# A change to a kernel

A Trainium2 kernel in raw Bass. Each change is traced through the code before it is run; then its result is given, and at the end why.

## The inputs

The reference program's inputs, by name, type and shape:

~~~text
x: float32 [4, 1024, 512]
cond_1024: float32 [4, 512]
L0_cond_ln_g: float32 [512]
L0_cond_ln_b: float32 [512]
L0_cond_Wg: float32 [512, 512]
L0_cond_bg: float32 [512]
L0_cond_Wb: float32 [512, 512]
L0_cond_bb: float32 [512]
L0_cond_Wqkv: float32 [1536, 512]
L0_cond_bqkv: float32 [1536]
L0_cond_Wp: float32 [512, 512]
L0_cond_bp: float32 [512]
L0_cond_W1: float32 [2048, 512]
L0_cond_b1: float32 [2048]
L0_cond_W2: float32 [512, 2048]
L0_cond_b2: float32 [512]
~~~

## The kernel

This version passes the check below. Parts that the changes do not touch are left out, as marked.

~~~python
from contextlib import ExitStack
import concourse.bass as bass
from concourse import mybir
ALU = mybir.AluOpType
ACT = mybir.ActivationFunctionType
AX = mybir.AxisListType
F32 = mybir.dt.float32
FR = mybir.dt.float32r
F16 = mybir.dt.float16
# ... lines 10 to 43 stand in the diff
    H = D // HD
    DC = D // 128
    NV = B * H
    NT = B * N // 128
    ITERS = NV // 4
    PAIRS = NT // 2
    LEAD = N // 256 + 1
    QW = N // 4
    ROOT = float(D) ** 0.5
    SLOTS = 8
    LAST_TILES = PAIRS - LEAD
    FIRST_OUTS = H // 4
    END = ITERS - FIRST_OUTS
# ... lines 57 to 59 left out
    v_d = nc.dram_tensor("v_scratch", [NV, 128, N // 128, HD], F32, kind="Internal").ap()
# ... lines 61 to 64 left out
    att_heads = att_d.rearrange("b (h d) (e n) -> (b h) e d n", d=HD, e=4)
# ... lines 66 to 68 left out
    qk_heads = qk_d.rearrange("w b (h d) n -> w (b h) d n", d=HD)
    qk_pairs = qk_d.rearrange("w b (c p) (t n) -> w b t p c n", p=128, n=256)
    v_tiles = v_d.rearrange("(b h) p t c -> b t p h c", b=B)
    with ExitStack() as ctx:
        def sb(name, shape, dt=F32):
            return ctx.enter_context(nc.sbuf_tensor(name, shape, dt))
        def sem(name):
            return ctx.enter_context(nc.semaphore(name))
        ps_st = ctx.enter_context(nc.psum_tensor("ps_st", [128, 3, 512], F32))
        ps_a = ctx.enter_context(nc.psum_tensor("ps_a", [128, 2, 512], F32))
        ps_o = ctx.enter_context(nc.psum_tensor("ps_o", [128, 512], F32))
        ps_s = ctx.enter_context(nc.psum_tensor("ps_s", [128, 512], F32))
        ps_w = ctx.enter_context(nc.psum_tensor("ps_w", [128, 512], F32))
# ... lines 82 to 95 left out
        p32 = sb("p32", [128, SLOTS, 1024])
        root_s = sb("root_s", [128, HD])
# ... lines 98 to 104 left out
        h_tile = sb("h_tile", [128, 2, D])
# ... lines 106 to 156 left out
        pv_done = sem("pv_done")
        pair_added = sem("pair_added")
        sum_done = sem("sum_done")
# ... lines 160 to 165 left out
        gq_in = sem("gq_in")
        ln_stat = sem("ln_stat")
        ln_pool = sem("ln_pool")
# ... lines 169 to 221 left out
        LATE_HIGH_STEP = {4: 0, 5: 1}
# ... lines 223 to 227 left out
        ONE = 1
# ... lines 229 to 231 left out
        def need(eng, semaphore, value):
            if not isinstance(value, int) or value > 0:
                eng.wait_ge(semaphore, value)
# ... lines 235 to 240 left out
        p_rows = p32[:].rearrange("p a (b n) -> p (a b) n", n=512)
# ... lines 242 to 255 left out
        def ring_items(k):
            if k < 4:
                return [(2 * k, 1, 8 + 2 * k), (2 * k + 1, 1, 9 + 2 * k)]
            items = {4: [(8, 2, 0), (9, 2, 1), (10, 1, 16)], 5: [(11, 2, 2), (12, 2, 3)],
                     6: [(13, 2, 4), (14, 2, 5)], 7: [(15, 2, 6), (16, 2, 7)]}
            return items[k]
        def ring_uses(i, s, k, last):
            uses = []
            for pos, ahead, item in ring_items(k):
                if last and s + ahead > 3:
                    continue
                gone = 2 if last and s == 2 and item == 16 else 0
                uses.append((i + (s + ahead) // 4, (s + ahead) % 4, item,
                             A_LEAD + 17 * (4 * i + s) + pos - gone, (A_LEAD + 17 * s + pos) % 2))
            return uses
        def evacuated(stages, step):
# ... lines 272 to 277 stand in the diff
        def bank_of(fill, lead):
            return LEAD_BANK[fill] if lead else ps_w[:]
        def qk_slot(fill, part, lead):
            if lead and fill > 3:
                return p32[:, fill - 2, part * 512:(part + 1) * 512].bitcast(FR)
            return qkT_s[:, fill % 2, part, :]
        FIN_BANK = [ps_st[:, 0, :], ps_st[:, 1, :], ps_st[:, 2, :], ps_a[:, 0, :], ps_a[:, 1, :], ps_w[:], ps_s[:], ps_o[:]]
# ... lines 285 to 287 left out
        def _(sp):
# ... lines 289 to 295 left out
            for slot, row in ((1, ln_g), (2, ln_b), (3, bg), (4, bb)):
                sp.dma_start(small4[slot], row.rearrange("(a d) -> a d", a=1).to_broadcast([4, D])
# ... lines 298 to 316 left out
            def at_tile(tiles, T):
                per = N // 128
                part = tiles[bass.ds(T // per, 1), bass.ds(T % per, 1)]
# ... lines 320 to 334 left out
            def wait_pairs(pairs):
                for s in range(2):
                    sp.wait_ge(qk_out[s], 64 * pairs + ONE)
                    sp.wait_ge(v_out[s], 16 * pairs + ONE)
# ... lines 339 to 353 left out
            def store_att(v, s):
                slot = s % 2
                sp.wait_ge(o_taken, v + 1)
                for e in range(4):
                    sp.dma_start(att_heads[bass.ds(v, 1), e].rearrange("v d n -> (v d) n"),
                                 o_stage[HD * e:HD * e + HD, slot, 0:QW]).then_inc(att_out[slot], 16)
            def store_sums(v, s):
                slot = s % 2
                sp.wait_ge(s_taken, v + 1)
                for e in range(4):
                    sp.dma_start(sum_t[HD * e:HD * e + HD, s, :], o_stage[HD * e:HD * e + 1, slot, QW:2 * QW]
                                 ).then_inc(att_out[slot], 16)
# ... lines 366 to 380 left out
            def load_residual(pair, a):
                sp.wait_ge(out_summed, 2 * pair + ONE)
# ... lines 383 to 388 left out
            def load_pre(t):
# ... lines 390 to 395 left out
                if t == 0:
                    sp.wait_ge(rcp_out, 16 * LAST + ONE)
# ... lines 398 to 405 left out
            def store_fin(v, s):
                slot = s % 2
                sp.wait_ge(end_normed, s + 1)
                for e in range(4):
                    sp.dma_start(fin_t[HD * s:HD * s + HD, e * QW:(e + 1) * QW], o_stage[HD * e:HD * e + HD, slot, 0:QW]
                                 ).then_inc(att_out[slot], 16)
# ... lines 412 to 426 left out
            for s in range(2):
                sp.wait_ge(qk_out[s], 64 * (LEAD - 1) + ONE)
# ... lines 429 to 437 left out
            for a in range(2):
                sp.wait_ge(v_out[a], 16 * (LEAD - 1) + ONE)
# ... lines 440 to 446 left out
            def iteration(i, tiles, norms, outs, first=False, last=False, gather=False):
                pair = i - FIRST_OUTS
                for s in range(4):
                    u = 4 * i + s
                    for k in range(8):
                        step = 8 * s + k
                        if step == 0:
# ... lines 454 to 458 left out
                            wait_pairs(i + LEAD if tiles else PAIRS)
# ... lines 460 to 482 left out
                        if last and step == 5:
                            sp.wait_ge(out_pool, 10 * pair + ONE)
# ... lines 485 to 489 left out
                        if outs and step == OUT_LOAD_STEP and not last:
                            sp.wait_ge(out_pool, 10 * pair + ONE)
                            load_gain(go_s, go_in, pair)
                            sp.wait_ge(rcp_out, 16 * i + ONE)
# ... lines 494 to 512 left out
            for half in range(2):
                sp.wait_ge(fin_normed, half + 1)
                for e in range(2):
                    sp.dma_start(fin_t[3 * HD:4 * HD, e * QW + half * 128:e * QW + half * 128 + 128],
                                 o_stage[HD * e:HD * e + HD, 1, half * 128:half * 128 + 128]).then_inc(fin_in[half], 16)
# ... lines 518 to 525 left out
        def _(pe):
            f_ident = ident[:]
            def split_product(dst, left, right, count=range(12)):
                for n in count:
                    c, (lp, rp) = n // 3, SPLIT[n % 3]
                    mm = pe.matmul(dst, left[:, lp, c, :], right[:, rp, c, :], start=(n == 0), stop=(n == 11))
                return mm
            pe.wait_ge(id_ready, 1)
            for c in range(len(chunks)):
# ... lines 535 to 541 left out
                for d in range(DC):
                    mm = pe.transpose(bank[:, d * 128:(d + 1) * 128], raw_slot[c % 8][:, d * 128:(d + 1) * 128], f_ident)
                mm.then_inc(w_turned, 1)
                if c == NG - 1:
                    pe.wait_ge(s_small, 80)
                    for d in range(DC):
                        mm = pe.transpose(ps_w[:, d * 4:d * 4 + 4], small4[0][:, d * 128:(d + 1) * 128], f_ident[0:4, 0:4])
                    mm.then_inc(cond_turned, 1)
                    pe.wait_ge(cond_ready, 1)
                    for m in range(2):
                        for d in range(DC):
                            mm = pe.matmul(ps_a[0:4, m, :], condT[:, d, :],
                                           modT[:, m * DC + d, :], start=(d == 0), stop=(d == DC - 1))
                    mm.then_inc(mod_ready, 1)
            def stage(pair, fill, part, lead=False, lo=0, hi=6):
                bank = bank_of(fill, lead)
                if part == 0 and lo == 0:
                    before = LEAD_BEFORE[fill] if lead else fill - 1
                    pe.wait_ge(tile_ev, 8 * pair + before + 1 + PAIR_BEFORE)
                if fill < 2:
                    pe.wait_ge(ln_pool, 8 * pair + 4 * fill + 4)
                    for d in range(DC):
                        mm = pe.transpose(bank[:, d * 128:(d + 1) * 128], h_tile[:, fill, d * 128:(d + 1) * 128], f_ident)
                    mm.then_inc(tile_mm, 1)
# ... lines 566 to 568 left out
                if fill < 6:
                    w, chunk = (fill - 2) // 2, 2 * (fill % 2) + part
                    for n in range(2 * lo, 2 * hi):
                        d, (lp, rp) = n // 3, SPLIT[n % 3]
                        mm = pe.matmul(bank[:, part * 256:(part + 1) * 256],
                                       wqkv_s[:, lp, w, d, chunk * 128:(chunk + 1) * 128], hT_s[:, rp, d, :],
                                       start=(n == 0), stop=(n == 11))
                else:
                    tokens = slice((fill - 6) * 128, (fill - 5) * 128)
                    mm = split_product(bank, hT_s[:, :, :, tokens], wqkv_s[:, :, 2], range(6 * part + lo, 6 * part + hi))
                if part == 1 and hi == 6:
                    mm.then_inc(tile_mm, 1)
            def out_part(pair, a, part, lo=0, hi=6):
                P = 2 * pair + a
                if part == 0 and lo == 0:
                    pe.wait_ge(out_lo, P + 1 + OUT_BEFORE)
                    pe.wait_ge(out_summed, P + ONE)
                mm = split_product(ps_w[:], oT_s[:, a], wp_s[:], range(6 * part + lo, 6 * part + hi))
                if part == 1 and hi == 6:
                    mm.then_inc(out_projected, 1)
            def a_item(g, s, item, m, parity):
                v = 4 * g + s
                need(pe, a_used, m - 1)
# ... lines 592 to 600 left out
            def turned_scores(g, s, k, e):
# ... lines 602 to 606 left out
                need(pe, exp_done, 64 * g + 16 * s + ST_AFTER[2 * k + e] + 1)
                pe.matmul(ps_st[:, ST_BANK[2 * k + e], :], k_stack[0:98, s, k * 128:(k + 1) * 128],
                          q_stack[0:98, s, e * 512:(e + 1) * 512], start=True, stop=True).then_inc(st_ready, 1)
            def weighted(g, s, k):
                v = 4 * g + s
                if k == 0:
                    pe.wait_ge(v_in[s], 16 * g + 16)
                    if isinstance(g, int) and (g, s) == (0, 0):
                        pe.wait_ge(tile_ev, 8 * LEAD + PAIR_BEFORE)
                    need(pe, o_taken, v)
                if k % 2 == 0:
                    pe.wait_ge(exp_done, 64 * g + 16 * s + 2 * k + 4)
                for e in range(4):
                    mm = pe.matmul(ps_o[HD * e:HD * e + HD, 0:QW], v_head[:, s, k, :], p32[:, k, e * QW:(e + 1) * QW],
                                   start=(k == 0), stop=(k == 7))
                if k % 2:
                    mm.then_inc(pv_done, 1)
            def pair_sums(g, s, j):
                v = 4 * g + s
                if j == 0:
# ... lines 627 to 633 stand in the diff
                v = 4 * g + s
                if j == 0:
                    pe.wait_ge(s_taken, v)
                for k in (2 * j, 2 * j + 1):
                    for e in range(4):
                        mm = pe.matmul(ps_s[HD * e:HD * e + HD, 0:QW], root_s[:], p32[:, k, e * QW:(e + 1) * QW],
                                       start=(k == 0), stop=(k == 7))
                mm.then_inc(sum_done, 1)
            def fin_part(n):
# ... lines 643 to 645 left out
                for m, (left, rp) in enumerate(((fin_high, 0), (fin_high, 1), (fin_low, 0))):
                    mm = pe.matmul(FIN_BANK[n], left[:, rows], wp_s[:, rp, DC - 1, :], start=False, stop=(m == 2))
                mm.then_inc(fin_projected, 1)
            def pre_part(t):
                pe.wait_ge(pre_low, t + 1)
                if t == 0:
                    pe.wait_ge(out_summed, 2 * END + ONE)
                else:
                    pe.wait_ge(pre_added, t)
                for n in range(9):
                    c, (lp, rp) = n // 3, SPLIT[n % 3]
                    mm = pe.matmul(ps_w[:], oT_s[:, t % 2, lp, c, :], wp_s[:, rp, c, :], start=(n == 0), stop=(n == 8))
                mm.then_inc(pre_projected, 1)
# ... lines 659 to 661 left out
            with pe.Fori(0, LEAD - 1) as p:
# ... lines 663 to 667 left out
            for step in range(LEAD_STEPS):
                for m in range(*LEAD_SPAN.get(step, (0, 0))):
# ... lines 670 to 675 left out
            def iteration(i, tiles, outs, first=False, last=False, turning=False):
                pair = i - FIRST_OUTS
                for s in range(4):
                    for k in range(8):
                        step = 8 * s + k
                        uses = ring_uses(i, s, k, last)
                        def project(at):
                            if last:
                                if at == "end" and step in LATE_MM_STEP:
                                    for part in range(2):
                                        out_part(pair, LATE_MM_STEP[step], part)
# ... lines 687 to 693 stand in the diff
                                    stage(i + LEAD, fill, part, lo=lo, hi=hi)
                                elif fill >= 8 and outs:
                                    if (fill, part, lo) == (8, 0, 0):
                                        pe.wait_ge(tile_ev, 8 * (i + LEAD + 1 if tiles else PAIRS) + PAIR_BEFORE)
                                    out_part(pair, fill - 8, part, lo=lo, hi=hi)
                        project("start")
# ... lines 700 to 702 left out
                        if last and (s, k) == (3, 7):
                            after = None
                        if after:
                            turned_scores(*after, 0)
                        project("mid")
                        for use in uses[1:2]:
# ... lines 709 to 729 stand in the diff
                                    slab_sums(i, s, j)
# ... lines 731 to 740 stand in the diff
            iteration(0, True, False, first=True)
            with pe.Fori(1, FIRST_OUTS) as i:
                iteration(i, True, False)
            with pe.Fori(FIRST_OUTS, LAST_TILES - 1) as i:
                iteration(i, True, True)
            iteration(LAST_TILES - 1, True, True)
            iteration(LAST_TILES, False, True, turning=True)
            with pe.Fori(LAST_TILES + 1, ITERS - 1) as i:
                iteration(i, False, True)
            iteration(ITERS - 1, False, True, last=True)
            for k in range(6, 8):
                weighted(ITERS - 1, 3, k)
# ... lines 753 to 767 left out
        def _(act):
# ... lines 769 to 782 left out
            def tile_high(pair, fill, lead=False):
# ... lines 784 to 790 left out
                act.wait_ge(qk_out[half], 64 * pair + (0 if lead else 32 * w) + ONE)
# ... lines 792 to 799 left out
            def take_out(v, s, end=False):
                act.wait_ge(pv_done, 4 * v + 4)
                if not (isinstance(v, int) and v < 2):
                    act.wait_ge(att_out[s % 2], ATT_LAST if end else 128 * (v // 2))
                nc.scalar.activation(o_stage[:, s % 2, 0:QW], ps_o[:, 0:QW], ACT.Copy).then_inc(o_taken, 1)
            def take_sums(v, s):
                act.wait_ge(sum_done, 4 * v + 4)
                nc.scalar.activation(o_stage[:, s % 2, QW:2 * QW], ps_s[:, 0:QW], ACT.Copy).then_inc(s_taken, 1)
            def pre_split(t):
                act.wait_ge(pre_normed, t + 1)
                if t < 2:
                    act.wait_ge(out_projected, 2 * LATE + t + 1 + OUT_BEFORE)
                else:
                    act.wait_ge(pre_projected, t - 1)
# ... lines 814 to 824 stand in the diff
                tile_high(0, a, lead=True)
            with act.Fori(0, LEAD - 1) as p:
                for fill in range(2, 6):
                    tile_high(p, fill, lead=True)
                for a in range(2):
# ... lines 830 to 832 left out
            def iteration(i, tiles, outs, first=False, last=False, turning=False):
                pair = i - FIRST_OUTS
                for step in range(32):
                    s, k = step // 8, step % 8
                    fill = TAKEN_AT.get(step) if tiles else None
                    if first and step == 2:
                        for half in range(2):
                            act.wait_ge(qk_out[half], 64 * LEAD + ONE)
                    if fill in (0, 1):
                        tile_high(i + LEAD, fill)
                    paired = tiles or (turning and s == 0)
                    exps(i, step, paired)
                    if k == 2 and not (first and s == 0):
                        take_out(4 * i + s - 1, (s + 3) % 4, end=last and s == 3)
                    if k == (6 if paired else 2) and not (first and s == 0):
# ... lines 848 to 854 stand in the diff
                        pre_split(PRE_HIGH_STEP[step])
            iteration(0, True, False, first=True)
            with act.Fori(1, FIRST_OUTS) as i:
                iteration(i, True, False)
            with act.Fori(FIRST_OUTS, LAST_TILES - 1) as i:
                iteration(i, True, True)
            iteration(LAST_TILES - 1, True, True)
            iteration(LAST_TILES, False, True, turning=True)
            with act.Fori(LAST_TILES + 1, ITERS - 1) as i:
                iteration(i, False, True)
            iteration(ITERS - 1, False, True, last=True)
            for half in range(2):
                act.wait_ge(fin_normed, half + 1)
                for e in range(2, 4):
                    nc.scalar.dma_start(fin_t[3 * HD:4 * HD, e * QW + half * 128:e * QW + half * 128 + 128],
                                        o_stage[HD * e:HD * e + HD, 1, half * 128:half * 128 + 128]).then_inc(fin_in[half], 16)
            for half in range(2):
                for slot in range(2):
                    act.wait_ge(att_out[slot], ATT_LAST + 64 * (1 - slot))
# ... lines 874 to 882 left out
        def _(dve):
            V = nc.vector
            V.memset(root_s[:], ROOT)
# ... lines 886 to 894 left out
            def tile_stats(pair, a):
                dve.wait_ge(x_in[a], 16 * pair + 16)
                need(dve, ln_pool, 8 * (pair - 1) + 4 * a + 4)
# ... lines 898 to 902 left out
            V.tensor_tensor(small4[0], ps_a[0:4, 0, :], small4[3], ALU.add).then_inc(gain_chain, 1)
            V.tensor_tensor(small4[4], ps_a[0:4, 1, :], small4[4], ALU.add).then_inc(gain_chain, 1)
# ... lines 905 to 908 left out
            V.tensor_tensor(small4[4], small4[4], small4[2], ALU.add).then_inc(gain_chain, 1)
# ... lines 910 to 918 left out
            def take(pair, fill, lead=False):
# ... lines 920 to 935 left out
                else:
                    a = fill - 6
                    dve.wait_ge(tile_mm, 8 * pair + fill + 1)
                    dve.wait_ge(v_out[a], 16 * pair + ONE)
                    V.tensor_tensor(v_parts[:, a, :, :], bank.rearrange("p (h d) -> p h d", h=H),
                                    bv_s[:].rearrange("p (h d) -> p h d", h=H), ALU.add).then_inc(tile_ev, 1)
            def recips(i):
                for half in range(2):
                    dve.wait_ge(att_out[half], 256 * (i + 1))
                dve.wait_ge(rcp_out, 16 * i + ONE)
                V.reciprocal(rcp_t[:], sum_t[:]).then_inc(rcp_done, 1)
            def out_sum(pair, a):
                P = 2 * pair + a
                dve.wait_ge(out_projected, P + 1 + OUT_BEFORE)
                dve.wait_ge(res_ready, P + 1)
                dve.wait_ge(out_pool, 10 * pair + ONE)
                V.tensor_tensor(h1_t[:, a, :], ps_w[:], res_t[:, a, :], ALU.add).then_inc(out_summed, 1)
            def out_stats(P, a):
                dve.wait_ge(out_summed, P + 1 + ONE)
                stats(h1_t[:, a, :], obn_t[:, a, :], omv_t[:, a, :], out_stat)
            def pre_sum(t):
# ... lines 957 to 959 left out
                V.tensor_tensor(acc[t], ps_w[:], acc[t], ALU.add).then_inc(pre_added, 1)
# ... lines 961 to 967 left out
            def last_norm():
                dve.wait_ge(pv_done, 4 * NV)
                dve.wait_ge(sum_done, 4 * NV)
                dve.wait_ge(att_out[1], ATT_LAST)
                for half in range(2):
                    cols = slice(half * 128, half * 128 + 128)
                    V.reciprocal(fin_rcp[:, cols], ps_s[:, cols]).then_inc(fin_chain, 1)
# ... lines 975 to 988 left out
            def fin_rows(n):
# ... lines 990 to 994 left out
                V.scalar_tensor_tensor(out=acc[t], in0=FIN_BANK[n], scalar=fin_std[:, n, 0:1], in1=gq_s[:, 0, :],
                                       op0=ALU.add, op1=ALU.mult).then_inc(fin_chain, 1)
                done = 6 + n - sum(m < n for m in ACT_TILES)
                dve.wait_ge(fin_chain, done)
                V.scalar_tensor_tensor(out=acc[t], in0=acc[t], scalar=fin_std[:, n, 1:2], in1=FIN_BANK[n],
                                       op0=ALU.mult, op1=ALU.add).then_inc(fin_y, 1)
# ... lines 1001 to 1003 left out
            def ring_row(g, s, m, parity):
                dve.wait_ge(a_ready, m + 1)
                need(dve, row_in[s % 2], 64 * g + 32 * (s // 2))
# ... lines 1007 to 1019 left out
            with dve.Fori(0, LEAD - 1) as p:
# ... lines 1021 to 1026 left out
            for step in range(LEAD_STEPS):
                for m in range(*LEAD_SPAN.get(step, (0, 0))):
# ... lines 1029 to 1031 left out
                    else:
                        ring_item(v, item, m, m % 2)
                    if (v, item) == (0, 15):
                        max_negated(0, 0, m)
                fill = evacuated(LEAD_STAGE, step)
                if fill is not None:
# ... lines 1038 to 1044 stand in the diff
                        step = 8 * s + k
                        uses = ring_uses(i, s, k, last)
                        def ring(some):
                            for g, sa, item, m, parity in some:
                                if item == 16:
                                    ring_row(g, sa, m, parity)
# ... lines 1051 to 1057 stand in the diff
                        ring(uses[:1])
                        if tiles and fill in (0, 1):
                            take(i + LEAD, fill)
                        ring(uses[1:])
                        if split and k == 3:
                            max_negated(*split, A_LEAD + 17 * (4 * i + s) + 7)
                        if tiles and fill in range(2, 8):
                            take(i + LEAD, fill)
                        if step == RECIP_STEP and not first:
                            recips(i - 1)
                        if outs:
                            for a in sums:
                                out_sum(pair, a)
                                if last:
                                    out_stats(2 * pair + a, a)
                        if last and step in PRE_ADD_STEP:
                            pre_sum(PRE_ADD_STEP[step])
                        if last and s > 0 and k == 4:
# ... lines 1076 to 1090 stand in the diff
            last_norm()
            for n in range(8):
                fin_stats(n)
                if n % 2 and n > 1:
                    fin_rows(n - 3)
                    fin_rows(n - 2)
# ... lines 1097 to 1099 left out
        def _(pool):
            G = nc.gpsimd
            for semaphore in start_at_one:
                pool.sem_inc(semaphore, ONE)
# ... lines 1104 to 1106 left out
            G.memset(minus_half[:], -0.5)
            G.memset(eps_s[:], EPS)
            G.memset(zero_s[:], 0.0)
            G.memset(ident[:], 0.0).then_inc(id_zero, 1)
            pool.wait_ge(id_zero, 1)
            G.affine_select(out=ident[:], in_=ident[:], compare_op=ALU.not_equal, fill=1.0, base=0,
                            pattern=[[-1, 128]], channel_multiplier=1).then_inc(id_ready, 1)
            pool.wait_ge(id_ready, 1)
            for a in range(2):
                G.dma_start(mark_d[a], ident[0:1, 0:16]).then_inc(y_out[a], 16)
            def power(mv, std, chain):
                G.tensor_tensor(std[:, 1:2], mv[:, 1:2], eps_s[:, 0:1], ALU.add)
                G.tensor_tensor(std[:, 0:1], zero_s[:, 0:1], mv[:, 0:1], ALU.subtract)
                pool.drain()
                G.tensor_tensor(std[:, 1:2], std[:, 1:2], minus_half[:, 0:1], ALU.pow).then_inc(chain, 1)
                pool.drain()
            def norm_scale(pair, a):
                pool.wait_ge(ln_stat, 2 * pair + a + 1)
                need(pool, tile_mm, 8 * (pair - 1) + a + 1)
                power(mv_t[:, a, :], std_t[:, a, :], ln_pool)
                G.tensor_scalar(h_tile[:, a, :], x_tile[:, a, :], std_t[:, a, 0:1], std_t[:, a, 1:2], ALU.add, ALU.mult
                                ).then_inc(ln_pool, 1)
            def norm_gain(pair, a):
# ... lines 1130 to 1132 left out
                G.tensor_tensor(h, h, gq_s[:, 0, :], ALU.mult).then_inc(ln_pool, 1)
                pool.wait_ge(ln_pool, 8 * pair + 4 * a + 3)
                G.tensor_tensor(h, h, gq_s[:, 1, :], ALU.add).then_inc(ln_pool, 1)
            def out_norm(pair, a):
                pool.wait_ge(att_in[a], 16 * pair + 16)
                pool.wait_ge(scale_in[a], 64 * pair + 64)
                G.tensor_tensor(att_t[:, a], att_t[:, a], scale_t[:, a], ALU.mult).then_inc(out_normed, 1)
            def out_low(pair, a):
                pool.wait_ge(out_hi, 2 * pair + a + 1)
                G.tensor_tensor(oT_s[:, a, 1], att_t[:, a], oT_s[:, a, 0].bitcast(F32), ALU.subtract).then_inc(out_lo, 1)
            def residual(pair, a):
                pool.wait_ge(res_in[a], 16 * pair + 16)
                G.tensor_tensor(res_t[:, a, :], res_t[:, a, :], bp_s[:], ALU.add).then_inc(res_ready, 1)
            def out_scale(pair, a, count, gains=None):
                pool.wait_ge(out_stat, 2 * pair + a + 1)
                pool.wait_ge(y_out[a], 16 * pair + 16)
                power(omv_t[:, a, :], ostd_t[:, a, :], out_pool)
                y = y_t[:, a, :]
                G.tensor_scalar(y, h1_t[:, a, :], ostd_t[:, a, 0:1], ostd_t[:, a, 1:2], ALU.add, ALU.mult
                                ).then_inc(out_pool, 1)
                pool.wait_ge(out_pool, count + 2)
                pool.wait_ge(go_in, 16 * pair + 16 if gains is None else gains)
                G.tensor_tensor(y, y, go_s[:, 0, :], ALU.mult).then_inc(out_pool, 1)
            def out_finish(pair, a, count):
                y = y_t[:, a, :]
                pool.wait_ge(out_pool, count + 3)
                G.tensor_tensor(y, y, go_s[:, 1, :], ALU.add).then_inc(out_pool, 1)
                pool.wait_ge(out_pool, count + 4)
                G.tensor_tensor(y, y, h1_t[:, a, :], ALU.add).then_inc(out_pool, 1)
                pool.wait_ge(out_pool, count + 5)
                G.dma_start(out_rows[bass.ds((2 * pair + a) * 128, 128), :], y).then_inc(y_out[a], 16)
            def acc_add(t):
                pool.wait_ge(acc_in[t // 4], 64)
                G.tensor_tensor(acc[t], acc[t], bp_s[:], ALU.add).then_inc(acc_ready, 1)
            def pre_norm(t):
                pool.wait_ge(pre_in[t % 2], 80 * (t // 2) + 80)
                rows = att_t[:, t % 2, 0:DC - 1]
                G.tensor_tensor(rows, rows, scale_t[:, t % 2, 0:DC - 1], ALU.mult).then_inc(pre_normed, 1)
            def pre_rest(t):
                pool.wait_ge(pre_high, t + 1)
                both = oT_s[:, t % 2, :, 0:DC - 1]
                G.tensor_tensor(both[:, 1], att_t[:, t % 2, 0:DC - 1], both[:, 0].bitcast(F32), ALU.subtract).then_inc(pre_low, 1)
            def last_iteration(i):
                count = 10 * LATE + ONE
                for step in range(32):
                    s, k = step // 8, step % 8
                    if step == 1:
                        finish_late(LATE - 1, 0)
                    if step == 3:
                        for a in range(2):
                            out_norm(LATE, a)
                    if step == 5:
                        for a in range(2):
                            out_low(LATE, a)
                    if step == 7:
                        finish_late(LATE - 1, 1)
                        for a in range(2):
                            residual(LATE, a)
                    if step == 11:
                        out_scale(LATE, 0, count)
# ... lines 1193 to 1196 left out
                    if step == 13:
                        out_finish(LATE, 0, count)
                    if step == 15:
                        out_scale(LATE, 1, count + 5)
                    if step == 17:
                        out_finish(LATE, 1, count + 5)
            def fin_power(m):
                pool.wait_ge(fin_stat, 2 * m + 2)
                both = slice(2 * m, 2 * m + 2)
                G.tensor_tensor(fin_std[:, both, 1], fin_mv[:, both, 1], eps_s[:], ALU.add)
                G.tensor_tensor(fin_std[:, both, 0], zero_s[:], fin_mv[:, both, 0], ALU.subtract)
                pool.drain()
                G.tensor_tensor(fin_std[:, both, 1], fin_std[:, both, 1], minus_half[:], ALU.pow).then_inc(fin_pow, 1)
            def fin_last(n, taken, count):
                t = FIN_ORDER[n]
                if n in ACT_TILES:
                    pool.wait_ge(fin_act, taken)
                    G.tensor_tensor(acc[t], acc[t], gq_s[:, 0, :], ALU.mult).then_inc(fin_pool, 1)
                    pool.wait_ge(fin_pool, count + 1)
                    G.tensor_tensor(acc[t], acc[t], fin_copy[ACT_TILES.index(n)], ALU.add).then_inc(fin_pool, 1)
                    pool.wait_ge(fin_pool, count + 2)
                else:
# ... lines 1219 to 1226 stand in the diff
            pool.wait_ge(bv_ready, 2)
            for a in range(2):
                norm(0, a)
            with pool.Fori(0, LEAD - 1) as p:
                for a in range(2):
# ... lines 1232 to 1234 left out
            def finish_late(pair, part):
                count = 10 * pair + 5 + ONE
                if part == 0:
                    out_scale(pair, 1, count)
                else:
                    out_finish(pair, 1, count)
            def iteration(i, tiles, norms, outs, first=False, late=True, gather=False):
                pair = i - FIRST_OUTS
                ahead = i + LEAD
                for step in range(32):
                    s, k = step // 8, step % 8
                    if k in PAIR_ADD_STEP and (tiles or (gather and s == 0 and k < 4)):
                        j = PAIR_ADD_STEP[k]
                        if j < 2:
# ... lines 1249 to 1274 stand in the diff
            iteration(FIRST_OUTS, True, True, True, late=False)
            with pool.Fori(FIRST_OUTS + 1, LAST_TILES - 1) as i:
                iteration(i, True, True, True)
            iteration(LAST_TILES - 1, True, False, True)
            iteration(LAST_TILES, False, False, True, gather=True)
            with pool.Fori(LAST_TILES + 1, ITERS - 1) as i:
                iteration(i, False, False, True)
# ... lines 1282 to 1305 left out
~~~

## The check

Each version is built for the chip and then run in the instruction-level simulator with its race detector on. The run must end, and the outputs must be finite and agree with the reference within bounds. A version can fail by a data race, a semaphore race, a deadlock, NaN or inf, wrong values, a read of memory that it has not written, or a refusal by the build. The simulator fills memory that was never written with NaN and refuses most reads of bytes that still belong to an earlier tile.

## Change 1, to the kernel above

~~~diff
--- before.py
+++ after.py
@@ -10,34 +10,52 @@
 BF16 = mybir.dt.bfloat16
 EPS = 1e-05
 SPLIT = [(0, 0), (0, 1), (1, 0)]
-PROJECTED = {(0, "start"): [(0, 0, 0, 6)], (1, "start"): [(1, 0, 0, 6)],
-             (2, "mid"): [(2, 0, 0, 6)], (2, "end"): [(2, 1, 0, 6)]}
-for _fill in range(3, 10):
-    PROJECTED[4 * _fill - 8, "end"] = [(_fill, 0, 0, 6)]
-    PROJECTED[4 * _fill - 6, "mid"] = [(_fill, 1, 0, 3)]
-    PROJECTED[4 * _fill - 6, "end"] = [(_fill, 1, 3, 6)]
-for _step in (4, 12, 20, 28):
-    _fill = _step // 4 + 2
-    PROJECTED[_step, "end"] = [(_fill, 0, 0, 3)]
-    PROJECTED[_step, "last"] = [(_fill, 0, 3, 6)]
-EVACUATED = {0: 0, 1: 1, 2: 3, 3: 7, 4: 11, 5: 15, 6: 19, 7: 23, 8: 27, 9: 31}
+PROJECTED = {(0, "start"): [(0, 0, 0, 6)], (0, "end"): [(1, 0, 0, 6)],
+             (2, "end"): [(2, 0, 0, 6)], (3, "mid"): [(2, 1, 0, 3)], (3, "end"): [(2, 1, 3, 6)]}
+for _fill in range(3, 9):
+    PROJECTED[4 * _fill - 7, "end"] = [(_fill, 0, 0, 4)]
+    PROJECTED[4 * _fill - 6, "mid"] = [(_fill, 0, 4, 6)]
+    PROJECTED[4 * _fill - 6, "end"] = [(_fill, 1, 0, 2)]
+    PROJECTED[4 * _fill - 5, "mid"] = [(_fill, 1, 2, 4)]
+    PROJECTED[4 * _fill - 5, "end"] = [(_fill, 1, 4, 6)]
+PROJECTED[29, "end"] = [(9, 0, 0, 6)]
+PROJECTED[30, "mid"] = [(9, 1, 0, 3)]
+PROJECTED[30, "end"] = [(9, 1, 3, 6)]
+EVACUATED = {0: 0, 1: 1, 2: 4, 3: 8, 4: 12, 5: 16, 6: 20, 7: 24, 8: 28, 9: 31}
+PROJECTED_SHORT = {}
+for _fill in (8, 9):
+    PROJECTED_SHORT[4 * _fill - 8, "end"] = [(_fill, 0, 0, 6)]
+    PROJECTED_SHORT[4 * _fill - 6, "mid"] = [(_fill, 1, 0, 3)]
+    PROJECTED_SHORT[4 * _fill - 6, "end"] = [(_fill, 1, 3, 6)]
+PROJECTED_SHORT[28, "end"] = [(9, 0, 0, 3)]
+PROJECTED_SHORT[28, "last"] = [(9, 0, 3, 6)]
+EVACUATED_SHORT = {8: 27, 9: 31}
 LN_STEP = {5: 0, 7: 1}
-OUT_STATS_STEP = {28: 0, 31: 1}
-PAIR_ADD_STEP = {0: 2, 2: 3, 4: 0, 6: 1}
-LATE_STEP = {1: 0, 3: 1}
-NORM_SCALE_STEP = {7: 0, 11: 1}
-NORM_GAIN_STEP = {9: 0, 13: 1}
-RESIDUAL_STEP = {15: 0, 16: 1}
-OUT_NORM_STEP = {18: 0, 19: 1}
-OUT_LOW_STEP = {21: 0, 23: 1}
-OUT_SCALE_STEP = {29: 0}
-OUT_FINISH_STEP = {31: 0}
-V_STORE_STEP = {21: 0, 25: 1}
+OUT_STATS_STEP = {29: 0}
+OUT_STATS_LATE = 2
+OUT_STATS_SHORT = {28: 0, 31: 1}
+PAIR_ADD_STEP = {1: 2, 2: 3, 5: 0, 6: 1}
+OUT_SCALE_STEP = {31: 0}
+OUT_FINISH_LATE = {3: 0, 11: 1}
+OUT_SCALE_LATE = {7: 1}
+RESIDUAL_STEP = {12: 0, 24: 1}
+NORM_SCALE_STEP = {15: 0, 20: 1}
+NORM_GAIN_STEP = {16: 0, 28: 1}
+OUT_NORM_STEP = {19: 0, 24: 1}
+OUT_LOW_STEP = {23: 0, 27: 1}
+OUT_HIGH_STEP = {22: 0, 25: 1}
+LATE_SHORT = {1: 0, 3: 1}
+RESIDUAL_SHORT = {15: 0, 16: 1}
+OUT_NORM_SHORT = {18: 0, 19: 1}
+OUT_LOW_SHORT = {21: 0, 23: 1}
+OUT_SCALE_SHORT = {29: 0}
+OUT_FINISH_SHORT = {31: 0}
+OUT_HIGH_SHORT = {19: 0, 21: 1}
+V_STORE_STEP = {22: 0, 26: 1}
 RECIP_STEP = 9
 RECIP_STORE_STEP = 10
 RESIDUAL_LOAD_STEP = 1
 OUT_LOAD_STEP = 14
-OUT_HIGH_STEP = {19: 0, 21: 1}
 def conditioned_attention(nc, x, cond, ln_g, ln_b, Wg, bg, Wb, bb, Wqkv, bqkv, Wp, bp, out):
     B, N, D = x.shape
     HD = 32
@@ -272,6 +290,8 @@
             stage = stages.get(step - 1)
             return stage[0] if stage and (stage[1] == 1 or stage[0] < 2) else None
         TAKEN_AT = {step: fill for fill, step in EVACUATED.items()}
+        TAKEN_SHORT = {step: fill for fill, step in EVACUATED_SHORT.items()}
+        SUM_SLOT = [2, 3, 6, 7]
         W_BANK = [ps_st[:, 0, :], ps_st[:, 1, :], ps_st[:, 2, :], ps_s[:]]
         LEAD_BANK = W_BANK + [ps_st[:, 0, :], ps_st[:, 1, :], ps_w[:], ps_o[:]]
         LEAD_BEFORE = [4 - 8, 5 - 8, 2 - 8, 3 - 8, 0, 1, 6 - 8, 7 - 8]
@@ -627,7 +647,7 @@
                     need(pe, s_taken, v)
                 pe.wait_ge(pair_added, 16 * g + 4 * s + j + 1)
                 for e in range(4):
-                    mm = pe.matmul(ps_s[HD * e:HD * e + HD, 0:QW], root_s[:], p32[:, 2 * j + 1, e * QW:(e + 1) * QW],
+                    mm = pe.matmul(ps_s[HD * e:HD * e + HD, 0:QW], root_s[:], p32[:, SUM_SLOT[j], e * QW:(e + 1) * QW],
                                    start=(j == 0), stop=(j == 3))
                 mm.then_inc(sum_done, 1)
             def slab_sums(g, s, j):
@@ -687,7 +707,7 @@
                                 if at == "end" and step in PRE_MM_STEP:
                                     pre_part(PRE_MM_STEP[step])
                                 return
-                            for fill, part, lo, hi in PROJECTED.get((step, at), ()):
+                            for fill, part, lo, hi in (PROJECTED if tiles else PROJECTED_SHORT).get((step, at), ()):
                                 if fill < 8 and tiles:
                                     if fill == 0 and outs:
                                         pe.wait_ge(out_summed, 2 * pair + ONE)
@@ -709,21 +729,28 @@
                             a_item(*use)
                         if after:
                             turned_scores(*after, 1)
-                        if last:
+                        if last or tiles:
                             for use in uses[2:]:
                                 a_item(*use)
                         before = (i - (s == 0), (s - 1) % 4)
-                        if k % 2:
-                            behind = not (first and s == 0)
-                            paired = tiles or (turning and s == 0 and k < 7)
-                            if paired and k == 7:
-                                pair_sums(i, s, 0)
-                            elif paired and behind:
-                                pair_sums(*before, (k + 1) // 2)
+                        behind = not (first and s == 0)
+                        finishing = turning and s == 0
+                        if k == 0 and behind and (tiles or finishing):
+                            for j in (0, 1):
+                                pair_sums(*before, j)
+                            for j in range(4, 8):
+                                weighted(*before, j)
+                        if k == 4 and behind and (tiles or finishing):
+                            for j in (2, 3):
+                                pair_sums(*before, j)
+                        if k == 4 and tiles:
+                            for j in range(4):
+                                weighted(i, s, j)
+                        if k % 2 and not tiles:
                             for j in (k - 3, k - 2):
                                 if j >= 0:
                                     weighted(i, s, j)
-                                elif behind:
+                                elif not finishing:
                                     weighted(*before, j + 8)
                             if turning and s == 0 and k == 7:
                                 for j in (0, 1):
@@ -731,10 +758,10 @@
                             elif turning and s == 1 and k == 1:
                                 for j in (2, 3):
                                     slab_sums(*before, j)
-                            elif not paired:
+                            elif not finishing:
                                 slab_sums(*(before if k == 1 else (i, s)), (k - 3) // 2 % 4)
                         project("end")
-                        if not last:
+                        if not last and not tiles:
                             for use in uses[2:]:
                                 a_item(*use)
                         project("last")
@@ -814,11 +841,12 @@
                 nc.scalar.activation(oT_s[:, t % 2, 0, 0:DC - 1], att_t[:, t % 2, 0:DC - 1], ACT.Copy).then_inc(pre_high, 1)
             def exps(i, step, paired):
                 n, k = 64 * i + 2 * step, step % 8
-                freed = 16 * i + 4 * (step // 8) + k // 2 - 3
+                j = 2 * (k // 4) + k % 2 if paired else k // 2
+                freed = 16 * i + 4 * (step // 8) + j - 3
                 for e in range(2):
                     act.wait_ge(st_ready, n + e + 1)
                     if e == 0:
-                        need(act, pair_added if paired and k % 2 == 0 else sum_done, freed)
+                        need(act, pair_added if paired and k not in SUM_SLOT else sum_done, freed)
                     nc.scalar.activation(p32[:, k, e * 512:(e + 1) * 512], ps_st[:, ST_BANK[2 * k + e], :], ACT.Exp
                                          ).then_inc(exp_done, 1)
             for a in range(2):
@@ -848,7 +876,7 @@
                         take_sums(4 * i + s - 1, (s + 3) % 4)
                     if fill in (2, 3, 4, 5):
                         tile_high(i + LEAD, fill)
-                    highs = LATE_HIGH_STEP if last else OUT_HIGH_STEP
+                    highs = LATE_HIGH_STEP if last else OUT_HIGH_STEP if tiles else OUT_HIGH_SHORT
                     if outs and step in highs:
                         out_high(pair, highs[step])
                     if last and step in PRE_HIGH_STEP:
@@ -1038,7 +1066,7 @@
                     take(LEAD - 1, fill, lead=True)
                 if step in (2, 5):
                     tile_stats(LEAD, step // 3)
-            def iteration(i, tiles, norms, outs, first=False, last=False):
+            def iteration(i, tiles, norms, outs, first=False, last=False, late=True, closing=False):
                 pair = i - FIRST_OUTS
                 for s in range(4):
                     for k in range(8):
@@ -1051,7 +1079,7 @@
                                 else:
                                     ring_item(sa, item, m, parity)
                         split = None if last and s == 3 else (i + (s + 1) // 4, (s + 1) % 4)
-                        fill = TAKEN_AT.get(step)
+                        fill = (TAKEN_AT if tiles else TAKEN_SHORT).get(step)
                         sums = [fill - 8] if fill in (8, 9) else []
                         if last:
                             sums = [LATE_SUM_STEP[step]] if step in LATE_SUM_STEP else []
@@ -1076,15 +1104,19 @@
                             end_norm(4 * i + s - 1, s - 1)
                         if norms and step in LN_STEP:
                             tile_stats(i + LEAD + 1, LN_STEP[step])
-                        if outs and step in OUT_STATS_STEP and not last:
-                            a = OUT_STATS_STEP[step]
+                        if outs and tiles and late and step == OUT_STATS_LATE:
+                            out_stats(2 * pair - 1, 1)
+                        stats_at = OUT_STATS_SHORT if not tiles or closing else OUT_STATS_STEP
+                        if outs and step in stats_at and not last:
+                            a = stats_at[step]
                             out_stats(2 * pair + a, a)
             iteration(0, True, True, False, first=True)
             with dve.Fori(1, FIRST_OUTS) as i:
                 iteration(i, True, True, False)
-            with dve.Fori(FIRST_OUTS, LAST_TILES - 1) as i:
+            iteration(FIRST_OUTS, True, True, True, late=False)
+            with dve.Fori(FIRST_OUTS + 1, LAST_TILES - 1) as i:
                 iteration(i, True, True, True)
-            iteration(LAST_TILES - 1, True, False, True)
+            iteration(LAST_TILES - 1, True, False, True, closing=True)
             with dve.Fori(LAST_TILES, ITERS - 1) as i:
                 iteration(i, False, False, True)
             iteration(ITERS - 1, False, False, True, last=True)
@@ -1219,8 +1251,9 @@
                     pool.wait_ge(fin_y, taken)
                 G.tensor_tensor(acc[t], acc[t], gq_s[:, 1, :], ALU.add).then_inc(fin_ready, 1)
             def pair_add(g, s, j):
-                pool.wait_ge(pv_done, 16 * g + 4 * s + j + 1)
-                G.tensor_tensor(p32[:, 2 * j + 1, :], p32[:, 2 * j, :], p32[:, 2 * j + 1, :], ALU.add).then_inc(pair_added, 1)
+                slot = SUM_SLOT[j]
+                pool.wait_ge(pv_done, 16 * g + 4 * s + 2 * (j // 2) + 2)
+                G.tensor_tensor(p32[:, slot, :], p32[:, slot - 2, :], p32[:, slot, :], ALU.add).then_inc(pair_added, 1)
             def norm(pair, a):
                 norm_scale(pair, a)
                 norm_gain(pair, a)
@@ -1249,26 +1282,35 @@
                             pair_add(i, s, j)
                         elif not (first and s == 0):
                             pair_add(i - (s == 0), (s - 1) % 4, j)
-                    if outs and late and step in LATE_STEP:
-                        finish_late(pair - 1, LATE_STEP[step])
+                    if outs and late and tiles:
+                        if step in OUT_FINISH_LATE:
+                            a = OUT_FINISH_LATE[step]
+                            out_finish(pair - 1, a, 10 * pair - 10 + 5 * a + ONE)
+                        if step in OUT_SCALE_LATE:
+                            finish_late(pair - 1, 0)
+                    if outs and not tiles:
+                        if gather and step == 0:
+                            out_finish(pair - 1, 0, 10 * pair - 10 + ONE)
+                        if step in LATE_SHORT:
+                            finish_late(pair - 1, LATE_SHORT[step])
+                    if outs and tiles and step in OUT_LOW_STEP:
+                        out_low(pair, OUT_LOW_STEP[step])
                     if norms and step in NORM_SCALE_STEP:
                         norm_scale(ahead + 1, NORM_SCALE_STEP[step])
                     if norms and step in NORM_GAIN_STEP:
                         norm_gain(ahead + 1, NORM_GAIN_STEP[step])
                     if gather and step in ACC_ADD_STEP:
                         acc_add(ACC_ADD_STEP[step])
-                    if outs and step in RESIDUAL_STEP:
-                        residual(pair, RESIDUAL_STEP[step])
-                    if outs and step in OUT_NORM_STEP:
-                        out_norm(pair, OUT_NORM_STEP[step])
-                    if outs and step in OUT_LOW_STEP:
-                        out_low(pair, OUT_LOW_STEP[step])
-                    if outs and step in OUT_SCALE_STEP:
-                        a = OUT_SCALE_STEP[step]
-                        out_scale(pair, a, 10 * pair + 5 * a + ONE)
-                    if outs and step in OUT_FINISH_STEP:
-                        a = OUT_FINISH_STEP[step]
-                        out_finish(pair, a, 10 * pair + 5 * a + ONE)
+                    if outs and step in (RESIDUAL_STEP if tiles else RESIDUAL_SHORT):
+                        residual(pair, (RESIDUAL_STEP if tiles else RESIDUAL_SHORT)[step])
+                    if outs and step in (OUT_NORM_STEP if tiles else OUT_NORM_SHORT):
+                        out_norm(pair, (OUT_NORM_STEP if tiles else OUT_NORM_SHORT)[step])
+                    if outs and not tiles and step in OUT_LOW_SHORT:
+                        out_low(pair, OUT_LOW_SHORT[step])
+                    if outs and step in (OUT_SCALE_STEP if tiles else OUT_SCALE_SHORT):
+                        out_scale(pair, 0, 10 * pair + ONE)
+                    if outs and not tiles and step in OUT_FINISH_SHORT:
+                        out_finish(pair, 0, 10 * pair + ONE)
             iteration(0, True, True, False, first=True)
             with pool.Fori(1, FIRST_OUTS) as i:
                 iteration(i, True, True, False)
~~~

### Trace

1. The hunks, in order.
   - Step tables: new PROJECTED and EVACUATED for tile iterations, `_SHORT` tables for the others, and new Pool, ACT and SP steps.
   - `TAKEN_SHORT` and `SUM_SLOT = [2, 3, 6, 7]` are added. `pair_sums` reads slot `SUM_SLOT[j]` of p32 into ps_s.
   - PE `project` picks its table by `tiles`. Ring items are issued earlier. `weighted` and `pair_sums` are batched at k = 0 and k = 4 (ps_o, ps_s, pv_done, sum_done).
   - ACT `exps` has a new `freed`; out_high has a new step table.
   - DVE moves the second out_stats to step 2 of the next iteration, with `late` and `closing`.
   - Pool `pair_add` takes new slots and a new pv_done wait. out_scale, out_finish, residual and the norms move (out_pool, ln_pool).

2. Slots of p32. `pair_add` j adds slot-2 into slot, so the groups are j0={0,2}, j1={1,3}, j2={4,6}, j3={5,7}. The old pairs were {2j, 2j+1}. Together they cover all eight slots once, and `pair_sums` reads 2, 3, 6, 7 with start at j=0 and stop at j=3. The sum is complete.

3. Does `pair_add` overwrite a slot that PE still reads? It waits for pv_done 16g+4s+2*(j//2)+2. pv_done rises after k=1,3,5,7. For j=0,1 the target is 2, so slabs 0..3 are done; for j=2,3 it is 4, so all are done. The increments sit on matmuls, and the Trainium skill's TensorE page says matmuls complete in program order. The in-place add cannot meet a pending read.

4. Does exps overwrite too soon? `freed` is 4v+j-3 with j = 2*(k//4)+k%2: k=0..7 gives 0,1,0,1,2,3,2,3. Slots 0,1,4,5 wait on pair_added and 2,3,6,7 on sum_done. For v=1: k=0 waits pair_added 1, k=1 waits 2, k=2 waits sum_done 1, k=3 waits 2, k=4 pair_added 3, k=6 sum_done 3, k=7 sum_done 4. Each names the last reader of the same slot in unit v-1. For v=0 the largest value is 0 and `need` skips it.

5. Is there a cycle in one unit, say v=5? PE k=4: `pair_sums(before,2..3)`, which needs Pool k=1,2, which need pv_done 20, set by PE k=0 (`weighted(before, 4..7)`). That needs exps 6,7 of unit 4, which need sum_done of unit 3, issued at PE k=4 of unit 4. PE k=4 then runs `weighted(i, s, 0..3)`, needing o_taken 5, which ACT gives at k=2 after pv_done 20. Pool k=5,6 follow. PE k=0 of unit 6 takes pair_added j=0,1. All arrows point backwards.

6. ps_s: `pair_sums` j=0 of unit v waits s_taken v, set by ACT k=6 in unit v, after sum_done 4(v-1)+4 from PE k=4. PE issues j=0 of unit v only at k=0 of unit v+1, so it waits on something earlier.

7. The turn, iteration LAST_TILES, s=0. k=0 finishes the previous unit's 0,1 sums and slabs 4..7; k=4 does sums 2,3; Pool with `gather` and k<4 gives j=2,3 at k=1,2. Weighted at k=3,5,7 covers slabs 0..5, and s=1, k=1 covers 6,7. k=1 at s=0 does nothing because of `elif not finishing`. Slabs 0,1 are summed at k=7 after s_taken from ACT k=6, then 2,3 at s=1 k=1. In s=1 exps uses k//2 with sum_done. No slab is lost or doubled.

8. PROJECTED. Fill 3: step 5 end (0,0,4), 6 mid (0,4,6), 6 end (1,0,2), 7 mid (1,2,4), 7 end (1,4,6): both parts run 0..6 and only the last increments tile_mm. Taken at 8. Fill 8: 25 to 27, taken at 28. Fill 9: 29 and 30, taken at 31. Each part 0 comes after the previous take (fill 2 at step 4, then fill 3 at step 5). The short table gives 24, 26, 26 and 28, 28, 30, 30, as the old one did, with takes at 27 and 31.

9. Fill 1 at step 0 "end" waits tile_ev of fill 0. DVE takes fill 0 at step 0 after `ring(uses[:1])`, and ACT does tile_high(0) before exps. PE has issued uses 0 and 1 and more by then. h_tile slot 1 needs ln_pool +8, from Pool step 28 of the iteration before. ACT step 1 waits for tile_mm of fill 1, while the exps that PE at step 0 waits on are of step 0 and earlier. The exact ST_AFTER is left out, but it must name earlier scores of the bank. No cycle appears.

10. Output path: Pool out_norm 19/24, ACT out_high 22/25, Pool out_low 23/27, PE 25/29. ACT step 25 needs Pool step 24; Pool 27 needs ACT 25; PE 29 needs Pool 27. At Pool step 24 residual(1) runs first and needs only the SP load of step 1. It runs before `out_sum(1)` at 31; residual(0) at 12 is before 28.

11. out_pool counts, pair p. Iteration step 31: +1,+2,+3. Next iteration step 3: out_finish(a=0) waits +3, +4, +5. Step 7: `finish_late(pair-1, 0)` gives +6..+8. Step 11: out_finish with count 10p+5+ONE waits 8,9,10. The order is unbroken, and each dependent pair has its wait. SP's gain load at step 14 waits `out_pool, 10*pair + ONE`, past step 11, so go_s is not replaced while in use. DVE out_sum at 28 has the same wait, which protects h1_t and omv_t.

12. out_stat. Step 29: stats a=0, used by Pool step 31. Step 2 next: `out_stats(2*pair-1, 1)`, used by Pool step 7. FIRST_OUTS has `late=False` on both engines. LAST_TILES-1 has `closing=True`, giving 28 and 31, and still does the late one at step 2. LAST_TILES has tiles False, so no second copy; Pool there does out_finish(a=0) at step 0, then scale at 1 and finish at 3. Counts stay 2 per pair. The body of `stats` is left out; its arguments carry no step count.

13. Layer norm: the order scale 0 (15), gain 0 (16), scale 1 (20), gain 1 (28) is as before, so `8*pair+4*a+...` counts hold. DVE tile_stats at step 5 needs ln_pool 8*(pair-1)+4, finished in the previous iteration at 16, and a=1 at step 7 needs Pool 28. Fine.

14. Bank ps_w between a sum and a tile: fill 0 waits out_summed 2*pair+ONE, after DVE step 31; fill 8 waits tile_ev for fill 7, taken at 24. V stores at 22/26 follow takes at 20/24. The SP lines that store q and k are left out, so their steps are not judged.

15. First iteration: `weighted(0,0,0)` is at step 4 and still waits tile_ev 8*LEAD+PAIR_BEFORE before using ps_o. ACT waits qk_out 64*LEAD before slot 2. Pool skips j=2,3 at s=0 with `elif not (first and s == 0)`, and PE skips by `behind`.

16. Weighing: the riskiest access is the in-place add into slots 2,3 and the refilling by exps. The wait for `2 * (j // 2) + 2` and the new `freed` close it. No fault was found; what remains is the unseen SP and take lines. The forecast is that the version passes.

Verdict before the run: it passes the check (chance of passing: 82 in 100).

### Result

The version passed the check. It also gave the right result on a Trainium2 chip.

## Why change 1 passed

A near version failed with a data race:

~~~text
RaceCondition: Single-core race (core 0)
READ(h_tile) without proper synchronization with prior op WRITE(h_tile) which is Pool instruction #101, but this READ is only synchronized with Pool instructions through #97.
Prior Instruction I-13054 :  PL TensorTensor wait:S[gq_in]>=112 out=[dt.float32@h_tile_set:[[1024, 128], [1, 512]]] in=[dt.float32@h_tile_set:[[1024, 128], [1, 512]], dt.float32@gq_s_set:[[1024, 128], [1, 512]]] op=AluOpType.mult  update:S[ln_pool]++1
[cut]
~~~

From that version to this one:

~~~diff
--- before.py
+++ after.py
@@ -40,7 +40,7 @@
 OUT_SCALE_LATE = {7: 1}
 RESIDUAL_STEP = {12: 0, 24: 1}
-NORM_SCALE_STEP = {15: 0, 16: 1}
-NORM_GAIN_STEP = {19: 0, 28: 1}
-OUT_NORM_STEP = {20: 0, 24: 1}
+NORM_SCALE_STEP = {15: 0, 20: 1}
+NORM_GAIN_STEP = {16: 0, 28: 1}
+OUT_NORM_STEP = {19: 0, 24: 1}
 OUT_LOW_STEP = {23: 0, 27: 1}
 OUT_HIGH_STEP = {22: 0, 25: 1}
~~~

Pool's `ln_pool` is one running count for both tiles of a pair, so the place most easily broken was the order of the layer-norm pieces. `norm_scale` adds two increments (one inside `power`, one on the `tensor_scalar`) and `norm_gain` adds two more. In the passing tables, `NORM_SCALE_STEP = {15: 0, 20: 1}` and `NORM_GAIN_STEP = {16: 0, 28: 1}`, the order is scale 0, gain 0, scale 1, gain 1. The count relative to `8 * pair` becomes 2, 4, 6, 8. The wait `pool.wait_ge(ln_pool, 8 * pair + 4 * a + 3)` is therefore met only by the multiply before it.

The near version ran scale 1 at step 16, before gain 0 at 19. The count stood at 4 before gain 0's multiply, which made it 5, so the wait for 3 held nothing back. The message names that kind of multiply (`op=AluOpType.mult`, `S[ln_pool]++1`) as the unsynchronized write of h_tile; the reader is likely the add of `gq_s[:, 1, :]`. PE's `8 * pair + 4 * fill + 4` for fill 0 would also have been met early.

The rule, that a threshold on a shared counter names an instruction only while the issue order is kept, comes from the code and the message. The near version on a chip: not run.

The trace in hindsight. The forecast was right. Step 13 decided it: it gives the order scale 0 (15), gain 0 (16), scale 1 (20), gain 1 (28) and ties the `8*pair+4*a+...` counts to it, though step 16 ranked the p32 add as riskier.

Step 7 is false in "Slabs 0,1 are summed at k=7", "then 2,3 at s=1 k=1". `slab_sums` takes `(2 * j, 2 * j + 1)`, so j = 0, 1 at k=7 covers slabs 0 to 3, and j = 2, 3 covers 4 to 7.

Step 9 leaned on the left-out `ST_AFTER` and the take lines, step 10 on the left-out residual load, step 12 on the body of `stats`, and step 14 on the unseen stores. The pass shows no failure there for the tested sizes.

To carry over. When a schedule change moves instructions that share one counting semaphore, recount the value at each wait in the new issue order, and check that the instruction meant to meet the threshold is the one that does.
